# A change to a kernel

A Trainium2 kernel in raw Bass. Each change is traced through the code before it is run; then its result is given, and at the end why.

## The inputs

From the reference program:

~~~python
kernel_name = 'mk_perceiver_d2_seqx_r8_8d0760'
~~~

The reference program's inputs, by name, type and shape:

~~~text
x: float32 [32, 64, 256]
ctx_512: float32 [32, 1601, 64]
L0_xattn_Wq: float32 [256, 256]
L0_xattn_Wkv_expand: float32 [512, 64]
L0_xattn_Wout: float32 [256, 256]
L0_attn_Wq: float32 [256, 256]
L0_attn_bq: float32 [256]
L0_attn_Wk: float32 [256, 256]
L0_attn_bk: float32 [256]
L0_attn_Wv: float32 [256, 256]
L0_attn_bv: float32 [256]
L0_attn_Wo: float32 [256, 256]
L0_attn_bo: float32 [256]
L0_ffn_w1: float32 [1024, 256]
L0_ffn_w2: float32 [256, 1024]
L1_xattn_Wq: float32 [2048, 256]
L1_xattn_w_kc_q: float32 [16, 128, 192]
L1_xattn_w_kc_kv: float32 [16, 128, 64]
L1_xattn_W_qr: float32 [16, 192, 64]
L1_xattn_W_kr: float32 [16, 64, 64]
L1_xattn_Wo: float32 [256, 2048]
L1_attn_Wq: float32 [256, 256]
L1_attn_Wk: float32 [256, 256]
L1_attn_Wv: float32 [256, 256]
L1_attn_Wo: float32 [256, 256]
L1_ffn_gate_w: float32 [16, 256]
L1_ffn_sgate_w: float32 [1, 256]
L1_ffn_w13: float32 [16, 352, 256]
L1_ffn_w2: float32 [16, 256, 176]
L1_ffn_shared_gate_up_w: float32 [1408, 256]
L1_ffn_shared_down_w: float32 [256, 704]
~~~

## The kernel

This version passes the check below. Parts that the changes do not touch are left out, as marked.

~~~python
import math
from contextlib import ExitStack
import numpy as np
import concourse.bass as bass
from concourse import mybir
F32 = mybir.dt.float32
F32R = mybir.dt.float32r
BF16 = mybir.dt.bfloat16
ALU = mybir.AluOpType
ACT = mybir.ActivationFunctionType
AX = mybir.AxisListType
P = 128
B, S, D = 32, 64, 256
NT = B * S // P
DC = D // P
H, DH = 16, 16
# ... lines 17 to 20 left out
SK = 1601
DCX = 64
FF = 1024
# ... lines 24 to 26 left out
class Steps:
    def __init__(self, engine, sem):
        self.engine, self.sem, self.base, self.n = engine, sem, 0, 0
    def start(self, base):
        self.base, self.n = base, 0
    def done(self, instruction):
        instruction.then_inc(self.sem, 1)
        self.n += 1
        self.engine.wait_ge(self.sem, self.base + self.n)
def small_attention(nc, sb, pb, sem, kind, name, w, x_all, const, nth, steps_before):
    ident, mask, head_rows = const["ident"], const["mask"], const["head_rows"]
    G = range(SLOTS)
    before = nth * NT
# ... lines 40 to 48 left out
    prob = [sb(f"{name}_prob{g}", [P, H, S]) for g in G]
    rmax = [sb(f"{name}_rmax{g}", [P, H]) for g in G]
    probT = [sb(f"{name}_probT{g}", [P, NP, P]) for g in G]
    rden = [sb(f"{name}_rden{g}", [P, H]) for g in G]
# ... lines 53 to 78 left out
    s_exp = sem("attention_exp")
# ... lines 80 to 91 left out
    with nc.Block() as block:
# ... lines 93 to 113 left out
        def _(pe):
# ... lines 115 to 117 left out
            def turn_x(r, g):
                pe.wait_ge(s_xn, r * SLOTS + before + g + 1)
                for c in range(DC):
                    last = pe.transpose(front[g][:, c * P:(c + 1) * P], xn[g][:, c * P:(c + 1) * P], ident[:, :])
                last.then_inc(s_xT, 1)
# ... lines 123 to 155 left out
            def scores(r, g):
                pe.wait_ge(s_kTc, r * SLOTS + before + g + 1)
                pe.wait_ge(s_qbd, r * SLOTS + before + g + 1)
                pe.wait_ge(s_x, LEAD + r * SLOTS + before)
                for b in range(2):
                    for h in range(H):
                        c, i = divmod(h, H // 2)
                        last = pe.matmul(score[g][S * b:S * b + S, c, i * S:(i + 1) * S],
                                         qbd[g][:, c, i, b * S:(b + 1) * S], kT[g][:, c, b * S:(b + 1) * S],
                                         start=True, stop=True)
                last.then_inc(s_sc, 1)
            def turn_probs(r, g):
                pe.wait_ge(s_exp, r * SLOTS + before + g + 1)
                for j in range(NP):
                    last = pe.transpose(score[g][:, j // 4, (j % 4) * P:(j % 4 + 1) * P],
                                        prob[g][:, 2 * j:2 * j + 2, :], ident[:, :])
                last.then_inc(s_pT, 1)
            def values(r, g):
                pe.wait_ge(s_pTa, r * SLOTS + before + g + 1)
                pe.wait_ge(s_pTd, r * SLOTS + before + g + 1)
                for b in range(2):
                    for j in range(NP):
                        last = pe.matmul(score[g][S * b:S * b + S, 0, j * VW:(j + 1) * VW],
                                         probT[g][:, j, b * S:(b + 1) * S], vbd[g][:, b, j, :],
                                         start=True, stop=True)
                last.then_inc(s_o, 1)
# ... lines 182 to 193 left out
            with pe.Fori(0, ROUNDS) as r:
                for stage in (turn_x, project, turn_qk, scores, turn_probs, values, turn_heads, out):
# ... lines 196 to 198 left out
        def _(act):
            def keep_xT(r, g):
                act.wait_ge(s_xT, r * SLOTS + before + g + 1)
                act.copy(xnT[g][:, :, :], front[g][:, 0:D]).then_inc(s_xTc, 1)
            def keep_qkv(r, g):
                if kind == "context":
                    act.wait_ge(s_qk, LEAD + r * SLOTS + before + g + 1)
                    act.copy(qk[g][:, :], front[g][:, :]).then_inc(s_qkc, 1)
                if kind != "bias":
# ... lines 208 to 210 left out
                    act.copy(vbd[g][0:S, :, :, 0:DH], v[0:S, :, :, 0, :])
                    act.copy(vbd[g][S:P, :, :, DH:2 * DH], v[S:P, :, :, 1, :]).then_inc(s_vc, 1)
            def keep_kT(r, g):
                act.wait_ge(s_kT, r * SLOTS + before + g + 1)
                act.copy(kT[g][:, :, :], vps[g][:, 0, :]).then_inc(s_kTc, 1)
            def exps(r, g):
                act.wait_ge(s_shift, r * SLOTS + before + g + 1)
                act.activation(prob[g][:, :, :], prob[g][:, :, :], ACT.Exp, scale=DH ** -0.5).then_inc(s_exp, 1)
            def keep_probT(r, g):
                act.wait_ge(s_pT, r * SLOTS + before + g + 1)
                act.copy(probT[g][:, 0:4, :], score[g][:, 0, :]).then_inc(s_pTa, 1)
            def keep_headsT(r, g):
                act.wait_ge(s_oT, r * SLOTS + before + g + 1)
                act.copy(headsT[g][:, :, :], score[g][:, 1, 0:D]).then_inc(s_oTc, 1)
# ... lines 225 to 229 left out
        def _(dve):
# ... lines 231 to 233 left out
            def normalise(r, g):
                x = x_all[:, bass.ds(r * SLOTS + g, 1), :]
                step.done(dve.bn_stats(stats[g][:, :], x))
                dve.memset(mv[g][:, 2:3], 0.0)
                step.done(dve.bn_aggr(mv[g][:, 0:2], stats[g][:, :]))
                dve.tensor_scalar(mv[g][:, 1:2], mv[g][:, 1:2], EPS, None, ALU.add).then_inc(s_var, 1)
                dve.wait_ge(s_rstd, r * SLOTS + before + g + 1)
                dve.tensor_scalar(xn[g][:, :], x, mv[g][:, 0:1], rstd[g][:, 0:1], ALU.subtract, ALU.mult)\
                    .then_inc(s_xn, 1)
            def keep_qkv(r, g):
# ... lines 244 to 246 left out
                if kind == "bias":
                    dve.tensor_tensor(qk[g][:, :], front[g][:, :], w["bqk"][:, :], ALU.add).then_inc(s_qkc, 1)
                    dve.wait_ge(s_v, LEAD + r * SLOTS + before + g + 1)
                    dve.wait_ge(s_one, 3 * SLOTS * (nth + 1))
                    for e in range(2):
                        rows = slice(S * e, S * e + S)
                        for b in range(2):
                            v = vps[g][rows, b, :].rearrange("p (j e d) -> p j e d", e=2, d=DH)[:, :, e, :]
                            bv = w["bv"][rows, :].rearrange("p (j e d) -> p j e d", e=2, d=DH)[:, :, e, :]
                            last = dve.tensor_tensor(vbd[g][rows, b, :, e * DH:(e + 1) * DH], v, bv, ALU.add)
                    last.then_inc(s_vc, 1)
                else:
# ... lines 259 to 264 left out
                    dve.tensor_tensor(qk[g][:, :], t1[g][:, :], t2[g][:, :], ALU.add).then_inc(s_qkc, 1)
# ... lines 266 to 272 left out
            def shift(r, g):
                dve.wait_ge(s_sc, r * SLOTS + before + g + 1)
                sc = score[g][:, :, :].rearrange("p c (i k) -> p (c i) k", k=S)
                step.done(dve.tensor_tensor(prob[g][:, :, :], sc, mask[:, :].unsqueeze(1).broadcast_to([P, H, S]), ALU.add))
                step.done(dve.tensor_reduce(rmax[g][:, :], prob[g][:, :, :], AX.X, ALU.max))
                dve.tensor_tensor(prob[g][:, :, :], prob[g][:, :, :],
# ... lines 279 to 283 left out
            def scale_heads(r, g):
                dve.wait_ge(s_o, r * SLOTS + before + g + 1)
                o = score[g][:, 0, 0:NP * VW].rearrange("p (j v) -> p j v", v=VW)
                rd = rden[g][:, :].rearrange("p (j e) -> p j e", e=2)
                step.done(dve.reciprocal(rd, o[:, :, 2 * DH:VW]))
                dve.tensor_tensor(heads[g][:, :].rearrange("p (j e d) -> p j e d", e=2, d=DH),
                                  o[:, :, 0:2 * DH].rearrange("p j (e d) -> p j e d", d=DH),
                                  rd.unsqueeze(3).broadcast_to([P, NP, 2, DH]), ALU.mult).then_inc(s_on, 1)
            def update_x(r, g):
                dve.wait_ge(s_y, r * SLOTS + before + g + 1)
                x = x_all[:, bass.ds(r * SLOTS + g, 1), :]
                ins = dve.tensor_tensor(x, score[g][:, 0, 0:D].unsqueeze(1), x, ALU.add)
                if kind == "bias":
                    step.done(ins)
                    ins = dve.tensor_tensor(x, x, w["bo"][:, :].unsqueeze(1), ALU.add)
                ins.then_inc(s_x, 1)
            with dve.Fori(0, ROUNDS) as r:
                step.start(r * dve_steps + steps_before)
                for stage in (normalise, keep_qkv, spread_q, shift, keep_probT, scale_heads, update_x):
# ... lines 303 to 306 left out
CH, CK, CQ = 16, 128, 192
HALF = CQ // 2
CP = CH // 2
QW = CP * S
SKP = 1608
KQ = SKP // 4
KC = 402
NKC = SKP // KC
NKT = -(-SK // P)
NSUM = NKT - 1
PIECES = 16
def absorb_weights(nc, sem, a, wbig, mw, wvo):
    with ExitStack() as prep:
# ... lines 320 to 334 left out
        def big(pe, o, n):
            j, c = divmod(n, DC)
            for e in range(2):
                last = pe.matmul(o[:, e * CQ:(e + 1) * CQ], wq[:, 2 * j + e, c * P:(c + 1) * P],
                                 wkcq[:, 2 * j + e, :], start=True, stop=True)
            return last
        def rotated(pe, o, j):
            for cs in range(2):
                for e, tile, rows, cols in ((0, 0, slice(0, P), slice(0, P)), (0, 1, slice(0, 64), slice(P, CQ)),
                                            (1, 1, slice(64, P), slice(P, CQ)), (1, 2, slice(0, P), slice(0, P))):
                    at = (cs * 3 + tile) * DCX
                    last = pe.matmul(o[rows, at:at + DCX], wqrT[:, 2 * j + e, cs, cols], wkrT[:, 2 * j + e, :],
                                     start=True, stop=True)
            return last
        def values(pe, o, j):
            for e in range(2):
                last = pe.matmul(o[DCX * e:DCX * e + DCX, 0:D], wkckv[:, 2 * j + e, :], woT[:, 2 * j + e, :],
                                 start=True, stop=True)
            return last
        jobs = [(big, n, wbig[:, n % DC, n // DC, :], 2 * CQ) for n in range(CP * DC)]
        jobs += [(rotated, j, mw[:, j, :, :, :], 6 * DCX) for j in range(CP)]
        jobs += [(values, j, wvo[:, j, :], D) for j in range(CP)]
        with nc.Block() as block:
# ... lines 358 to 370 left out
            def _(act):
                for n, (_, _, kept, w) in enumerate(jobs):
                    if n % 2 == 1:
                        act.wait_ge(s_made, n + 1)
                        act.copy(kept, bank[n % 8][:, 0:w]).then_inc(s_act, 1)
def context_attention(nc, sb, pb, sem, a, x_all, const):
    ident = const["ident"]
    wbig = sb("cx_wbig", [P, DC, CP, 2 * CQ])
    mw = sb("cx_mw", [P, CP, 2, 3, DCX])
    wvo = sb("cx_wvo", [P, CP, D])
# ... lines 381 to 386 left out
    kr = sb("cx_kr", [DCX, SKP])
    k1 = [sb(f"cx_k1{i}", [P, SKP], F32R) for i in range(2)]
    k2 = [sb(f"cx_k2{i}", [P, SKP], F32R) for i in range(2)]
    kv = [sb(f"cx_kv{i}", [P, NKT, DCX]) for i in range(2)]
    q1 = [sb(f"cx_q1{i}", [P, 2, CP, S], F32R) for i in range(2)]
    q2 = [sb(f"cx_q2{i}", [P, 2, CP, S], F32R) for i in range(2)]
    qs = sb("cx_qs", [DCX, 2, CP, S])
    stats = sb("cx_stats", [P, 6])
    mv = sb("cx_mv", [P, 3])
    rstd = sb("cx_rstd", [P, 1])
    xn = sb("cx_xn", [P, D])
# ... lines 398 to 404 stand in the diff
    mhalf = sb("cx_mhalf", [P, PIECES // 2, 2])
    nmax = sb("cx_nmax", [P, PIECES // 2])
    nmh = sb("cx_nmh", [P, PIECES // 2], BF16)
    nml = sb("cx_nml", [P, PIECES // 2], BF16)
    rden = sb("cx_rden", [P, QW])
    summed = sb("cx_summed", [P, CP, S])
    heads = sb("cx_heads", [P, CP, 2, S])
    mx = [pb(f"cx_mx{i}", [P, 2, 512]) for i in range(2)]
    st = [pb(f"cx_st{e}", [P, 512]) for e in range(2)]
    av = pb("cx_av", [P, 512])
    misc = pb("cx_misc", [P, 512])
# ... lines 416 to 422 left out
    s_k1 = sem("cx_kh_kept")
    s_k2 = sem("cx_k2_kept")
# ... lines 425 to 443 left out
    s_rowk = sem("cx_max_row_kept")
    s_st = sem("cx_scores")
    s_exp = sem("cx_exp")
    s_av = sem("cx_values_added")
    s_acc = [sem("cx_even_sum"), sem("cx_odd_sum")]
    s_sum = sem("cx_denominators")
    s_rcp = sem("cx_reciprocals")
    s_avk = sem("cx_summed_kept")
    s_hd = sem("cx_heads_scaled")
    s_out = sem("cx_out")
    s_x = sem("cx_x_updated")
# ... lines 455 to 465 stand in the diff
        with engine.Fori(0, NT - 2) as t:
            batch(2 * t + 1, t, 1, True, True)
            batch(2 * t + 2, t + 1, 0, True, True)
        batch(B - 3, NT - 2, 1, True, True)
        batch(B - 2, NT - 1, 0, False, True)
        batch(B - 1, NT - 1, 1, False, False)
    def is_first(n):
        return isinstance(n, int) and n == 0
    with nc.Block() as block:
        @block.sync
        def _(sp):
# ... lines 477 to 480 left out
            with sp.Fori(1, B) as n:
                sp.wait_ge(s_kr, n * NKC)
                fetch(n)
        @block.gpsimd
        def _(pool):
            def rotate(n, c):
                cols = slice(c * KC, (c + 1) * KC)
                if c == 0:
                    pool.wait_ge(s_ctx, 32 * n + 32)
                pool.tensor_tensor(ctx[:, cols], ctx[:, cols], kcos[:, cols], ALU.mult)
                pool.tensor_tensor(ctxr[:, cols], ctxr[:, cols], ksin[:, cols], ALU.mult).then_inc(s_rope, 1)
            def root(t):
                pool.wait_ge(s_var, t + 1)
                pool.tensor_tensor(rstd[:, :], mv[:, 1:2], const["minus_half"][:, 0:1], ALU.pow).then_inc(s_rstd, 1)
            def add(n, kt):
                rows = slice(0, nk(kt))
                pool.wait_ge(s_exp, n * 2 * NKT + 2 * kt + 1)
                if kt == 1:
                    pool.wait_ge(s_sum, n)
# ... lines 500 to 506 stand in the diff
                    pool.memset(k2[i][DCX:P, :].bitcast(F32), 0.0).then_inc(s_set, 1)
                    pool.memset(q2[i][DCX:P, :, :, :].bitcast(F32), 0.0).then_inc(s_set, 1)
                pool.wait_ge(s_set, 4)
                for i in range(2):
                    pool.memset(k2[i][DCX:DCX + 1, :].bitcast(F32), 1.0).then_inc(s_set, 1)
                pool.wait_ge(s_set, 6)
                root(0)
                for n in range(2):
                    for c in range(NKC):
                        rotate(n, c)
# ... lines 517 to 528 stand in the diff
            def turn_keys(n, q):
                pe.wait_ge(s_kr, (n + 1) * NKC)
                if q == 1:
                    pe.wait_ge(s_kv, 2 * n + 1)
                for kt in range(8 * q, min(8 * q + 8, NKT)):
                    o, keys = misc[0:nk(kt), (kt % 8) * DCX:(kt % 8 + 1) * DCX], kr[:, kt * P:kt * P + nk(kt)]
                    if kt == 8 * q:
                        pe.matmul(o, keys, ident[0:DCX, 0:DCX], start=True, stop=True)
                    else:
                        last = pe.transpose(o, keys, ident[0:DCX, 0:DCX])
                last.then_inc(s_kt, 1)
            def turn_x(t):
                pe.wait_ge(s_xn, t + 1)
                if not is_first(t):
                    pe.wait_ge(s_mr, 2 * t * PIECES)
                for c in range(DC):
                    last = pe.transpose(mx[0][:, 0, c * P:(c + 1) * P], xn[:, c * P:(c + 1) * P], ident[:, :])
                last.then_inc(s_xT, 1)
            def big(t, j):
                if j == 0:
                    pe.wait_ge(s_xTc, t + 1)
                if j >= 2:
                    pe.wait_ge(s_rot, t * CP + j - 1)
# ... lines 552 to 557 left out
            def effective(t, j):
                pe.wait_ge(s_rot, t * CP + j + 1)
                at = (j % 4) * P
                for cs in range(2):
                    for i in range(2):
                        for e in range(2):
                            tile = (0, 2)[e] if i == 0 else 1
                            rows = slice(0, P) if i == 0 else slice(64 * e, 64 * e + 64)
                            last = pe.matmul(mx[j // 4][DCX * e:DCX * e + DCX, 1, at:at + P],
# ... lines 567 to 578 stand in the diff
                    pe.wait_ge(s_kl, n + 1)
                    pe.wait_ge(s_k2, n + 1)
                    if e == 0:
                        pe.wait_ge(s_q1a, 2 * t + 2)
                        pe.wait_ge(s_q2a, 2 * t + 2)
                    else:
                        pe.wait_ge(s_q1b, t + 1)
                        pe.wait_ge(s_q2b, t + 1)
                if not (is_first(n) and i < 2):
                    pe.wait_ge(s_mr, n * PIECES + max(i - 1, 0))
                q = q1[e][:, :, :, :].rearrange("p e j s -> p (e j s)")[:, (i // 2) * P:(i // 2 + 1) * P]
                for h in range(2):
                    lo = (2 * b + h) * KQ
                    last = pe.matmul(mx[b][:, h, 0:KQ], q, k1[e][:, lo:lo + KQ], start=True, stop=True)
                last.then_inc(s_mx, 1)
            def max_rows(n, p):
                if p == 0:
                    pe.wait_ge(s_nm, n + 1)
                    pe.wait_ge(s_kv, 2 * n + 2)
                else:
                    pe.wait_ge(s_rowk, 2 * n + 1)
                for i in range(4):
                    for part, (w, lo) in enumerate(((nmh, True), (nml, False))):
# ... lines 602 to 618 stand in the diff
                    pe.wait_ge(s_kv, 2 * n + 2)
                    if not is_first(n):
# ... lines 621 to 627 stand in the diff
                    pe.wait_ge(s_acc[p], (n + 1) * NSUM)
                pe.wait_ge(s_rowk, min(2 * n + 4, 2 * B) if isinstance(n, int) else 2 * n + 4)
                for p in range(2):
                    last = pe.matmul(misc[DCX * p:DCX * p + DCX, :], ones[:, :], acc[p][:, :], start=True, stop=True)
                last.then_inc(s_sum, 1)
            def out(t):
                pe.wait_ge(s_hd, 2 * t + 2)
                for j in range(CP):
                    last = pe.matmul(misc[:, 0:D], heads[:, j, :, :], wvo[:, j, :],
                                     start=(j == 0), stop=(j == CP - 1))
                last.then_inc(s_out, 1)
            def before():
                pe.wait_ge(s_set, 6)
                pe.wait_ge(s_one, 1)
# ... lines 642 to 690 stand in the diff
                    if not isinstance(n, int) or n >= 2:
                        act.wait_ge(s_av, (n - 1) * NKT)
                    act.copy(kv[e][:, 0:8, :], misc[:, :]).then_inc(s_kv, 1)
                else:
                    m = nk(NKT - 1)
                    act.copy(kv[e][:, 8:NKT - 1, :], misc[:, 0:(NKT - 9) * DCX])
                    act.copy(kv[e][0:m, NKT - 1, :], misc[0:m, (NKT - 9) * DCX:(NKT - 8) * DCX]).then_inc(s_kv, 1)
            def keep_x(t):
                act.wait_ge(s_xT, t + 1)
                act.copy(xnT[:, :, :], mx[0][:, 0, 0:D]).then_inc(s_xTc, 1)
            def keep_queries(t, g):
                act.wait_ge(s_eff, t * CP + 4 * g + 4)
                if g == 0 and not is_first(t):
                    act.wait_ge(s_st, (2 * t - 1) * 2 * NKT)
                    act.wait_ge(s_q2b, t)
                for e in range(2):
                    q = mx[g][DCX * e:DCX * e + DCX, 1, :].rearrange("p (j b s) -> p j b s", b=2, s=S)
                    for up in range(2):
                        act.copy(q1[0][DCX * up:DCX * up + DCX, e, 4 * g:4 * g + 4, :], q[:, :, 0, :])
                    last = act.copy(qs[:, e, 4 * g:4 * g + 4, :], q[:, :, 1, :])
                last.then_inc(s_q1a, 1)
            def odd_queries(t):
                if not is_first(t):
                    act.wait_ge(s_st, 2 * t * 2 * NKT)
                for up in range(2):
                    last = act.copy(q1[1][DCX * up:DCX * up + DCX, :, :, :], qs[:, :, :, :])
                last.then_inc(s_q1b, 1)
            def exps(n, kt):
# ... lines 719 to 729 stand in the diff
            def keep_summed(n):
                act.wait_ge(s_av, (n + 1) * NKT)
                if not is_first(n):
                    act.wait_ge(s_hd, n)
# ... lines 734 to 740 stand in the diff
                for g in range(2):
                    keep_queries(0, g)
# ... lines 743 to 765 stand in the diff
            def sum_keys(n, c):
                cols = slice(c * KC, (c + 1) * KC)
                dve.wait_ge(s_rope, n * NKC + c + 1)
                if c == 0 and not is_first(n):
                    dve.wait_ge(s_k2, n)
                    dve.wait_ge(s_kt, 2 * n)
                    dve.wait_ge(s_kl, n)
                dve.tensor_tensor(kr[:, cols], ctx[:, cols], ctxr[:, cols], ALU.add).then_inc(s_kr, 1)
            def keep_kl(n, e):
                dve.wait_ge(s_k1, n + 1)
                dve.wait_ge(s_kr, (n + 1) * NKC)
                dve.tensor_tensor(k1[e][DCX:P, :], kr[:, :], k1[e][0:DCX, :].bitcast(F32), ALU.subtract)\
                    .then_inc(s_kl, 1)
            def normalise(t, base):
                step.start(base)
# ... lines 781 to 784 left out
                dve.tensor_scalar(mv[:, 1:2], mv[:, 1:2], EPS, None, ALU.add).then_inc(s_var, 1)
                dve.wait_ge(s_rstd, t + 1)
                if not is_first(t):
                    dve.wait_ge(s_xT, t)
                dve.tensor_scalar(xn[:, :], x, mv[:, 0:1], rstd[:, 0:1], ALU.subtract, ALU.mult).then_inc(s_xn, 1)
            def rotate(t, j):
                dve.wait_ge(s_big, t * CP + j + 1)
                if j >= 2:
                    dve.wait_ge(s_eff, t * CP + j - 1)
                q = mx[j % 2][:, 0, 0:3 * P].rearrange("p (m b s) -> p m b s", b=2, s=S)
                for cs in range(2):
                    last = dve.tensor_tensor(turn[j % 2][:, cs, :, :, :], q,
                                             tab[:, cs, :, :].unsqueeze(2).broadcast_to([P, 3, 2, S]), ALU.mult)
                last.then_inc(s_rot, 1)
            def split(t, g):
                dve.wait_ge(s_q1a, 2 * t + g + 1)
                for e in range(2):
                    q = mx[g][DCX * e:DCX * e + DCX, 1, :].rearrange("p (j b s) -> p j b s", b=2, s=S)
                    last = dve.tensor_tensor(q2[0][0:DCX, e, 4 * g:4 * g + 4, :], q[:, :, 0, :],
                                             q1[0][0:DCX, e, 4 * g:4 * g + 4, :].bitcast(F32), ALU.subtract)
                last.then_inc(s_q2a, 1)
            def odd_queries(t):
                dve.wait_ge(s_q1b, t + 1)
                dve.tensor_tensor(q2[1][0:DCX, :, :, :], qs[:, :, :, :], q1[1][0:DCX, :, :, :].bitcast(F32),
                                  ALU.subtract).then_inc(s_q2b, 1)
            def reduce_max(n, i):
                dve.wait_ge(s_mx, n * PIECES + i + 1)
                dve.tensor_reduce(mhalf[:, i // 2, i % 2:i % 2 + 1], mx[i % 2][:, :, 0:KQ], AX.XY, ALU.max)\
                    .then_inc(s_mr, 1)
            def negate_max(n, base):
                step.start(base)
                dve.wait_ge(s_mr, (n + 1) * PIECES)
                step.done(dve.tensor_reduce(nmax[:, :], mhalf[:, :, :], AX.X, ALU.max, negate=True))
                step.done(dve.tensor_copy(nmh[:, :], nmax[:, :]))
                dve.tensor_tensor(nml[:, :], nmax[:, :], nmh[:, :], ALU.subtract).then_inc(s_nm, 1)
            def add(n, kt):
                rows = slice(0, nk(kt))
                dve.wait_ge(s_exp, n * 2 * NKT + 2 * kt + 2)
                if kt == 1:
                    dve.wait_ge(s_sum, n)
# ... lines 825 to 836 stand in the diff
            def update_x(t):
                dve.wait_ge(s_out, t + 1)
                x = x_all[:, bass.ds(t, 1), :]
                dve.tensor_tensor(x, misc[:, 0:D].unsqueeze(1), x, ALU.add).then_inc(s_x, 1)
            def before():
                dve.memset(ones[:, :], 1.0)
                dve.tensor_copy(identb[:, :], ident[:, :]).then_inc(s_one, 1)
                normalise(0, 0)
                for c in range(NKC):
                    sum_keys(0, c)
                keep_kl(0, 0)
                for j in range(CP):
                    rotate(0, j)
                    if j == 5:
                        split(0, 0)
                split(0, 1)
                for c in range(NKC):
                    sum_keys(1, c)
                for i in range(PIECES):
                    reduce_max(0, i)
                negate_max(0, 2)
# ... lines 858 to 890 stand in the diff
    f = np.float32
    a["cx_wq"] = inp["L1_xattn_Wq"].reshape(CH, CK, D).transpose(1, 0, 2)
    odd = np.concatenate([np.arange(P, CQ), np.arange(P)])
    wkcq = inp["L1_xattn_w_kc_q"].transpose(1, 0, 2)
    a["cx_wkcq"] = np.stack([wkcq[:, 0::2], wkcq[:, 1::2][:, :, odd]], axis=2).reshape(CK, CH, CQ)
    wqr = inp["L1_xattn_W_qr"]
# ... lines 897 to 916 left out
def quantise_rows(dve, step, rows, q_out, amax, inv, back, tmp):
    step.done(dve.tensor_reduce(amax, rows, AX.X, ALU.max, apply_absolute_value=True))
    step.done(dve.tensor_scalar(amax, amax, 1e-5, None, ALU.max))
    dve.tensor_scalar(back, amax, 1.0 / 127.0, None, ALU.mult)
    step.done(dve.reciprocal(inv, amax))
    step.done(dve.tensor_scalar(inv, inv, 127.0, None, ALU.mult))
    step.done(dve.tensor_scalar(tmp, rows, inv, ROUND, ALU.mult, ALU.add))
    step.done(dve.tensor_scalar(tmp, tmp, ROUND, 127.0, ALU.subtract, ALU.min))
    return dve.tensor_scalar(q_out, tmp, -128.0, None, ALU.max)
def quantised_mlp(nc, sb, pb, sem, a, x_all, const):
# ... lines 927 to 929 left out
    FC = FF // P
# ... lines 931 to 935 left out
    with ExitStack() as prep:
# ... lines 937 to 944 left out
        q1 = psb("f0_q1", [P, FC, D], BF16)
        q2 = psb("f0_q2", [P, DC, FF], BF16)
# ... lines 947 to 956 left out
        with nc.Block() as block:
            @block.vector
            def _(dve):
# ... lines 960 to 962 left out
                for w, q, lo, n, width in ((w1, q1, 0, FC, D), (w2, q2, FC, DC, FF)):
                    sc, rc = asum[:, lo:lo + n], rec[:, lo:lo + n]
                    step.done(dve.tensor_reduce(sc, w[:, :, :], AX.X, ALU.add, apply_absolute_value=True))
                    step.done(dve.tensor_scalar(sc, sc, 1.0 / width, 1e-5, ALU.mult, ALU.max))
                    step.done(dve.reciprocal(rc, sc))
                    step.done(dve.tensor_tensor(w[:, :, :], w[:, :, :], rc.unsqueeze(2).broadcast_to([P, n, width]),
                                                ALU.mult))
                    step.done(dve.tensor_scalar(w[:, :, :], w[:, :, :], ROUND, ROUND, ALU.add, ALU.subtract))
# ... lines 971 to 981 left out
            def _(pe):
                pe.wait_ge(s_q1, 1)
                for i in range(FC):
                    for c in range(DC):
                        pe.transpose(w1ps[:, c, i * P:(i + 1) * P], q1[:, i, c * P:(c + 1) * P], identb[:, :])
                        pe.transpose(w2ps[:, i, c * P:(c + 1) * P], q2[:, c, i * P:(i + 1) * P], identb[:, :])
# ... lines 988 to 1023 left out
    with nc.Block() as block:
# ... lines 1025 to 1062 left out
        def _(act):
            def keep_y1T(r, g):
                act.wait_ge(s_y1T, r * SLOTS + g + 1)
                act.copy(y1T[g][:, :, :], front[g][:, 0:P].bitcast(BF16)).then_inc(s_y1Tc, 1)
# ... lines 1067 to 1069 left out
            def keep_y2T(r, g):
                act.wait_ge(s_y2T, r * SLOTS + g + 1)
                act.copy(y2T[g][:, :, :], turned[g][:, :, :]).then_inc(s_y2Tc, 1)
# ... lines 1073 to 1077 left out
        def _(dve):
            step = Steps(dve, s_dve)
            dve.sem_inc(s_x, LEAD)
            def normalise(r, g):
                x = x_all[:, bass.ds(r * SLOTS + g, 1), :]
                step.done(dve.bn_stats(stats[g][:, :], x))
                dve.memset(mv[g][:, 2:3], 0.0)
                step.done(dve.bn_aggr(mv[g][:, 0:2], stats[g][:, :]))
                dve.tensor_scalar(mv[g][:, 1:2], mv[g][:, 1:2], EPS, None, ALU.add).then_inc(s_var, 1)
                dve.wait_ge(s_rstd, r * SLOTS + g + 1)
                step.done(dve.tensor_scalar(xn[g][:, :], x, mv[g][:, 0:1], rstd[g][:, 0:1], ALU.subtract, ALU.mult))
                quantise_rows(dve, step, xn[g][:, :], y1[g][:, :], amax[g][:, 0:1], inv[g][:, 0:1], back[g][:, 0:1],
                              tmp[g][:, 0:D]).then_inc(s_y1, 1)
# ... lines 1091 to 1098 left out
            def update_x(r, g):
                dve.wait_ge(s_down, r * SLOTS + g + 1)
                x = x_all[:, bass.ds(r * SLOTS + g, 1), :]
                step.done(dve.scalar_tensor_tensor(out=tmp[g][:, 0:D], in0=front[g][:, 0:D], scalar=back[g][:, 1:2],
                                                   in1=s2row[:, :], op0=ALU.mult, op1=ALU.mult))
                dve.tensor_tensor(x, tmp[g][:, 0:D].unsqueeze(1), x, ALU.add).then_inc(s_x, 1)
            with dve.Fori(0, ROUNDS) as r:
                step.start(r * dve_steps)
                for stage in (normalise, hidden, quantise_hidden, update_x):
# ... lines 1108 to 1114 left out
def experts_mlp(nc, sb, pb, sem, a, x_all, const):
# ... lines 1116 to 1120 left out
    before = sb("moe_before", [P, E, E])
# ... lines 1122 to 1134 left out
    RING = 3
# ... lines 1136 to 1141 left out
    acc = pb("moe_acc", [P, 512])
# ... lines 1143 to 1174 left out
    with nc.Block() as block:
# ... lines 1176 to 1187 left out
        def _(pe):
            pe.sem_inc(s_turn, LEAD)
            def turn_x(t, g):
                pe.wait_ge(s_xn, t + 1)
                for c in range(DC):
                    last = pe.transpose(front[:, c * P:(c + 1) * P], xn[g][:, c * P:(c + 1) * P], ident[:, :])
                last.then_inc(s_xT, 1)
# ... lines 1195 to 1200 left out
            def gate_up(t, g, e):
                if e >= RING:
                    pe.wait_ge(s_hid, LEAD + t * NE + e - RING + 1)
# ... lines 1204 to 1248 left out
        def _(act):
            act.sem_inc(s_turnc, LEAD)
            def keep_xT(t, g):
                act.wait_ge(s_xT, t + 1)
                act.copy(xnT[g][:, :, :], front[:, 0:D]).then_inc(s_xTc, 1)
            def router_exp(t, g):
# ... lines 1255 to 1257 left out
                act.activation(rw[g][:, E:E + 1], logit[g][:, E:E + 1], ACT.Exp, scale=-1.0).then_inc(s_rx, 1)
            def silus(t, e):
                act.wait_ge(s_gu, t * NE + e + 1)
                act.activation(silu[e % RING][:, :], gu[e % RING][:, 0:FE], ACT.Silu).then_inc(s_silu, 1)
# ... lines 1262 to 1283 left out
        def _(dve):
# ... lines 1285 to 1287 left out
            def normalise(t, g):
                x = x_all[:, bass.ds(t, 1), :]
                step.done(dve.bn_stats(stats[g][:, :], x))
                dve.memset(mv[g][:, 2:3], 0.0)
                step.done(dve.bn_aggr(mv[g][:, 0:2], stats[g][:, :]))
                dve.tensor_scalar(mv[g][:, 1:2], mv[g][:, 1:2], EPS, None, ALU.add).then_inc(s_var, 1)
                dve.wait_ge(s_rstd, t + 1)
                dve.tensor_scalar(xn[g][:, :], x, mv[g][:, 0:1], rstd[g][:, 0:1], ALU.subtract, ALU.mult)\
                    .then_inc(s_xn, 1)
# ... lines 1297 to 1324 left out
            def update_x(t):
                dve.wait_ge(s_acc, t + 1)
                x = x_all[:, bass.ds(t, 1), :]
                dve.tensor_tensor(x, acc[:, 0:D].unsqueeze(1), x, ALU.add).then_inc(s_x, 1)
# ... lines 1329 to 1377 left out
            def sb(name, shape, dt=F32):
                return stack.enter_context(nc.sbuf_tensor(name, shape, dt))
# ... lines 1380 to 1382 left out
        sb, _ = holder(whole)
# ... lines 1384 to 1436 left out
def _layout(inp):
    f = np.float32
    def rows(m):
# ... lines 1440 to 1479 left out
~~~

## The check

Each version is built for the chip and then run in the instruction-level simulator with its race detector on. The run must end, and the outputs must be finite and agree with the reference within bounds. A version can fail by a data race, a semaphore race, a deadlock, NaN or inf, wrong values, a read of memory that it has not written, or a refusal by the build. The simulator fills memory that was never written with NaN and refuses most reads of bytes that still belong to an earlier tile. The race detector takes semaphore waits and drains, with what follows from them, as order. Queue order serves between TensorE's matmuls and transposes, except in the row-tile case below; on another engine it does not order a compute instruction's write after an earlier compute instruction's read, whatever the distance. It also counts as data races, when nothing orders them, two engines on one PSUM bank and 32-partition quadrant, reads included; two matmuls from different row tiles of one tiling mode into one bank and quadrant; and two Pool instructions in which different Q7 cores both read or both write the same 16 partitions, the cores being counted from each operand's start partition. A wait on an engine's compute instruction covers its earlier compute instructions. Most reads of SBUF or PSUM bytes last written under another tensor's name are refused, padding included.

## Change 1, to the kernel above

~~~diff
--- before.py
+++ after.py
@@ -398,7 +398,7 @@
     xnT = sb("cx_xnT", [P, DC, P])
     turn = [sb(f"cx_turn{i}", [P, 2, 3, 2, S]) for i in range(2)]
     RING = 3
-    prob = [sb(f"cx_prob{i}", [P, 2, QW]) for i in range(RING)]
+    prob = [sb(f"cx_prob{i}", [P, 2, QW]) for i in range(RING + 1)]
     acc = [sb(f"cx_acc{e}", [P, QW]) for e in range(2)]
     ones = sb("cx_ones", [P, DCX])
     identb = sb("cx_identb", [P, P], BF16)
@@ -455,11 +455,17 @@
     s_dve = sem("cx_dve_step")
     def nk(kt):
         return min(P, SK - kt * P)
-    ROWS_AT = NKT - 2
-    def pieces(e, kt):
-        start = 5 if e else 2
-        first = lambda k: min(max(0, -(-(k - start) * PIECES // (ROWS_AT - start))), PIECES)
-        return range(first(kt), first(kt + 1))
+    HEADS_AT = 2
+    OUT_AT = 4
+    TURN_AT = 6
+    ROWS_AT = NKT - 3
+    SUM_AT = (8, 9, 11, 12)
+    def pieces(e, kt, third):
+        start, end = 3 * (5 if e else 3), 3 * ROWS_AT
+        first = lambda k: min(max(0, -(-(k - start) * PIECES // (end - start))), PIECES)
+        return range(first(3 * kt + third), first(3 * kt + third + 1))
+    def slot(kt):
+        return kt % RING if kt < NKT - 1 else RING
     def batches(engine, before, batch):
         before()
         batch(0, 0, 0, True, True)
@@ -500,7 +506,7 @@
                 else:
                     pool.wait_ge(s_acc[0], n * NSUM + kt - 1)
                 sofar = prob[0][rows, 0, :] if kt == 1 else acc[0][rows, :]
-                pool.tensor_tensor(acc[0][rows, :], sofar, prob[kt % RING][rows, 0, :], ALU.add)\
+                pool.tensor_tensor(acc[0][rows, :], sofar, prob[slot(kt)][rows, 0, :], ALU.add)\
                     .then_inc(s_acc[0], 1)
             def before():
                 for i in range(2):
@@ -517,12 +523,10 @@
             def batch(n, t, e, more, next):
                 for kt in range(1, NKT):
                     add(n, kt)
-                    if more and kt % 3 == 1 and kt >= 4:
-                        rotate(n + 2, kt // 3 - 1)
-                    if more and e == 0 and kt == 9:
+                    if more and kt % 2 == 1 and 3 <= kt < 3 + 2 * NKC:
+                        rotate(n + 2, kt // 2 - 1)
+                    if more and e == 0 and kt == ROWS_AT:
                         root(t + 1)
-                if more:
-                    rotate(n + 2, NKC - 1)
             batches(pool, before, batch)
         @block.tensor
         def _(pe):
@@ -567,12 +571,11 @@
                                              mw[rows, j, cs, tile, :], turn[j % 2][rows, cs, tile, :, :],
                                              start=(cs == 0 and i == 0), stop=(cs == 1 and i == 1))
                 last.then_inc(s_eff, 1)
-            def queries(t, kt):
-                for j in range(2 * kt, 2 * kt + 2):
-                    if 0 <= j - 2:
-                        effective(t, j - 2)
-                    if j < CP:
-                        big(t, j)
+            def queries(t, j):
+                if 2 <= j < CP + 2:
+                    effective(t, j - 2)
+                if j < CP:
+                    big(t, j)
             def max_scores(t, n, e, i):
                 b = i % 2
                 if i == 0:
@@ -602,17 +605,16 @@
                         last = pe.matmul(misc[0:1, i * P:(i + 1) * P], w[:, 4 * p + i:4 * p + i + 1], identb[:, :],
                                          start=(part == 0), stop=(part == 1))
                 last.then_inc(s_row, 1)
-            def scores(n, e, kt):
+            def scores(n, e, kt, p):
                 keys = slice(kt * P, kt * P + nk(kt))
-                for p in range(2):
-                    g = 2 * kt + p
-                    if not (is_first(n) and g < 2):
-                        pe.wait_ge(s_exp, n * 2 * NKT + g - 1)
-                    if g == 0:
-                        pe.wait_ge(s_rowk, 2 * n + 2)
-                    pe.matmul(st[p][0:nk(kt), :], k1[e][:, keys], q1[e][:, p, :, :], start=True, stop=False)
-                    pe.matmul(st[p][0:nk(kt), :], k2[e][:, keys], q2[e][:, p, :, :], start=False, stop=True)\
-                        .then_inc(s_st, 1)
+                g = 2 * kt + p
+                if not (is_first(n) and g < 2):
+                    pe.wait_ge(s_exp, n * 2 * NKT + g - 1)
+                if g == 0:
+                    pe.wait_ge(s_rowk, 2 * n + 2)
+                pe.matmul(st[p][0:nk(kt), :], k1[e][:, keys], q1[e][:, p, :, :], start=True, stop=False)
+                pe.matmul(st[p][0:nk(kt), :], k2[e][:, keys], q2[e][:, p, :, :], start=False, stop=True)\
+                    .then_inc(s_st, 1)
             def values(n, e, kt):
                 pe.wait_ge(s_exp, n * 2 * NKT + 2 * kt + 2)
                 if kt == 0:
@@ -621,7 +623,7 @@
                         pe.wait_ge(s_avk, n)
                 for p in range(2):
                     last = pe.matmul(av[DCX * p:DCX * p + DCX, :], kv[e][0:nk(kt), kt, :],
-                                     prob[kt % RING][0:nk(kt), p, :], start=(kt == 0), stop=(kt == NKT - 1))
+                                     prob[slot(kt)][0:nk(kt), p, :], start=(kt == 0), stop=(kt == NKT - 1))
                 last.then_inc(s_av, 1)
             def denominators(n):
                 for p in range(2):
@@ -642,49 +644,53 @@
                 turn_keys(0, 0)
                 turn_keys(0, 1)
                 turn_x(0)
-                for kt in range(CP // 2 + 1):
-                    queries(0, kt)
+                for j in range(CP + 2):
+                    queries(0, j)
                 for i in range(PIECES):
                     max_scores(0, 0, 0, i)
                 max_rows(0, 0)
                 max_rows(0, 1)
+                scores(0, 0, 0, 0)
+                scores(0, 0, 0, 1)
             def batch(n, t, e, more, next):
-                if more and e == 1:
-                    turn_x(t + 1)
-                scores(n, e, 0)
                 for kt in range(NKT):
-                    if kt + 1 < NKT:
-                        scores(n, e, kt + 1)
+                    if kt == 0 and more and e == 1:
+                        turn_x(t + 1)
+                    for third in range(3):
+                        if third == 2:
+                            values(n, e, kt)
+                        elif kt + 1 < NKT:
+                            scores(n, e, kt + 1, third)
+                        elif next:
+                            scores(n + 1, 1 - e, 0, third)
+                        if more and e == 1 and third < 2 and kt <= CP // 2:
+                            queries(t + 1, 2 * kt + third)
+                        if next:
+                            for i in pieces(e, kt, third):
+                                max_scores(t + e, n + 1, 1 - e, i)
                     if kt == 0 and not is_first(n):
                         denominators(n - 1)
-                    if more and e == 1 and kt <= CP // 2:
-                        queries(t + 1, kt)
-                    if next:
-                        for i in pieces(e, kt):
-                            max_scores(t + e, n + 1, 1 - e, i)
-                        if kt >= ROWS_AT:
-                            max_rows(n + 1, kt - ROWS_AT)
-                    values(n, e, kt)
-                    if kt == 2 and e == 0 and not is_first(n):
+                    if kt == OUT_AT and e == 0 and not is_first(n):
                         out(t - 1)
-                    if kt in (3, 4) and next:
-                        if kt == 3 and not is_first(n):
+                    if kt in (TURN_AT, TURN_AT + 1) and next:
+                        if kt == TURN_AT and not is_first(n):
                             if e == 0:
                                 pe.wait_ge(s_x, t)
                             else:
                                 pe.wait_ge(s_hd, n)
-                        turn_keys(n + 1, kt - 3)
+                        turn_keys(n + 1, kt - TURN_AT)
+                    if kt in (ROWS_AT, ROWS_AT + 1) and next:
+                        max_rows(n + 1, kt - ROWS_AT)
             batches(pe, before, batch)
             denominators(B - 1)
             out(NT - 1)
         @block.scalar
         def _(act):
-            def keep_keys(n, e):
+            def keep_keys(n, e, k, s_k):
                 act.wait_ge(s_kr, (n + 1) * NKC)
                 if not isinstance(n, int) or n >= 2:
                     act.wait_ge(s_st, (n - 1) * 2 * NKT)
-                act.copy(k1[e][0:DCX, :], kr[:, :]).then_inc(s_k1, 1)
-                act.copy(k2[e][0:DCX, :], kr[:, :]).then_inc(s_k2, 1)
+                act.copy(k[e][0:DCX, :], kr[:, :]).then_inc(s_k, 1)
             def keep_kv(n, e, q):
                 act.wait_ge(s_kt, 2 * n + q + 1)
                 if q == 0:
@@ -719,11 +725,17 @@
                 rows = slice(0, nk(kt))
                 for p in range(2):
                     act.wait_ge(s_st, n * 2 * NKT + 2 * kt + p + 1)
-                    if p == 0 and not (is_first(n) and kt < RING):
-                        act.wait_ge(s_av, n * NKT + max(kt - RING + 1, 0))
+                    if p == 0 and not (is_first(n) and (kt < RING or kt == NKT - 1)):
+                        if kt == NKT - 1:
+                            use, m = n - 1, NKT - 1
+                        elif kt < RING:
+                            use, m = n - 1, NKT - 1 - RING + kt
+                        else:
+                            use, m = n, kt - RING
+                        act.wait_ge(s_av, use * NKT + m + 1)
                         for s in s_acc:
-                            act.wait_ge(s, n * NSUM + (max(kt - RING, 1) if kt >= RING else 0))
-                    act.activation(prob[kt % RING][rows, p, :], st[p][rows, :], ACT.Exp).then_inc(s_exp, 1)
+                            act.wait_ge(s, use * NSUM + max(m, 1))
+                    act.activation(prob[slot(kt)][rows, p, :], st[p][rows, :], ACT.Exp).then_inc(s_exp, 1)
             def keep_rows(n, e, p):
                 act.wait_ge(s_row, 2 * n + p + 1)
                 act.copy(q2[e][DCX:DCX + 1, p, :, :], misc[0:1, :]).then_inc(s_rowk, 1)
@@ -734,7 +746,8 @@
                 act.copy(summed[:, :, :], av[:, :]).then_inc(s_avk, 1)
             def before():
                 act.wait_ge(s_set, 6)
-                keep_keys(0, 0)
+                keep_keys(0, 0, k1, s_k1)
+                keep_keys(0, 0, k2, s_k2)
                 keep_kv(0, 0, 0)
                 keep_kv(0, 0, 1)
                 keep_x(0)
@@ -743,23 +756,26 @@
                 keep_rows(0, 0, 0)
                 keep_rows(0, 0, 1)
             def batch(n, t, e, more, next):
-                if more and e == 1:
-                    keep_x(t + 1)
                 for kt in range(NKT):
                     exps(n, kt)
+                    if kt == 0 and not is_first(n):
+                        keep_summed(n - 1)
+                    if kt == 0 and more and e == 1:
+                        keep_x(t + 1)
                     if kt == 0 and e == 0:
                         odd_queries(t)
+                    if kt == 0 and next:
+                        keep_keys(n + 1, 1 - e, k1, s_k1)
                     if kt == 1 and next:
-                        keep_keys(n + 1, 1 - e)
-                    if kt in (3, 4):
-                        if next:
-                            keep_kv(n + 1, 1 - e, kt - 3)
-                    if kt in (3, 4) and more and e == 1:
-                        keep_queries(t + 1, kt - 3)
-                    if kt >= ROWS_AT and next:
+                        keep_keys(n + 1, 1 - e, k2, s_k2)
+                    if kt in (3, 5) and more and e == 1:
+                        keep_queries(t + 1, (kt - 3) // 2)
+                    if kt in (TURN_AT, TURN_AT + 1) and next:
+                        keep_kv(n + 1, 1 - e, kt - TURN_AT)
+                    if kt in (ROWS_AT, ROWS_AT + 1) and next:
                         keep_rows(n + 1, 1 - e, kt - ROWS_AT)
-                keep_summed(n)
             batches(act, before, batch)
+            keep_summed(B - 1)
         @block.vector
         def _(dve):
             step = Steps(dve, s_dve)
@@ -825,12 +841,14 @@
                 else:
                     dve.wait_ge(s_acc[1], n * NSUM + kt - 1)
                 sofar = prob[0][rows, 1, :] if kt == 1 else acc[1][rows, :]
-                dve.tensor_tensor(acc[1][rows, :], sofar, prob[kt % RING][rows, 1, :], ALU.add)\
+                dve.tensor_tensor(acc[1][rows, :], sofar, prob[slot(kt)][rows, 1, :], ALU.add)\
                     .then_inc(s_acc[1], 1)
+            def invert(n, half):
+                dve.wait_ge(s_sum, n + 1)
+                cols = slice(half * QW // 2, (half + 1) * QW // 2)
+                dve.reciprocal(rden[:, cols], misc[:, cols]).then_inc(s_rcp, 1)
             def scale_heads(n, e):
-                dve.wait_ge(s_sum, n + 1)
-                dve.reciprocal(rden[:, :], misc[:, :]).then_inc(s_rcp, 1)
-                dve.wait_ge(s_rcp, n + 1)
+                dve.wait_ge(s_rcp, 2 * n + 2)
                 dve.wait_ge(s_avk, n + 1)
                 dve.tensor_tensor(heads[:, :, e, :], summed[:, :, :], rden[:, :].rearrange("p (j s) -> p j s", s=S),
                                   ALU.mult).then_inc(s_hd, 1)
@@ -858,33 +876,35 @@
             def batch(n, t, e, more, next):
                 base = 4 + 6 * t + (4 if e else 0)
                 for kt in range(NKT):
+                    for third in range(3):
+                        if third == 1 and kt:
+                            add(n, kt)
+                        if third < 2 and more and e == 1 and kt < CP // 2:
+                            rotate(t + 1, 2 * kt + third)
+                        if next:
+                            for i in pieces(e, kt, third):
+                                reduce_max(n + 1, i)
                     if kt == 0 and e == 0:
                         odd_queries(t)
-                    if more and e == 1 and kt < CP // 2:
-                        rotate(t + 1, 2 * kt)
-                        rotate(t + 1, 2 * kt + 1)
-                    if kt == 1 and not is_first(n):
-                        scale_heads(n - 1, 1 - e)
-                    if kt:
-                        add(n, kt)
                     if kt == 1 and next:
                         keep_kl(n + 1, 1 - e)
-                    if kt == 3 and e == 0 and not is_first(n):
+                    if kt in (HEADS_AT, HEADS_AT + 1) and not is_first(n):
+                        invert(n - 1, kt - HEADS_AT)
+                        if kt == HEADS_AT + 1:
+                            scale_heads(n - 1, 1 - e)
+                    if kt in (3, 5) and more and e == 1:
+                        split(t + 1, (kt - 3) // 2)
+                    if kt == OUT_AT + 1 and e == 0 and not is_first(n):
                         update_x(t - 1)
-                    if kt in (3, 4) and more and e == 1:
-                        split(t + 1, kt - 3)
-                    if next:
-                        for i in pieces(e, kt):
-                            reduce_max(n + 1, i)
-                    if more and kt % 2 == 1 and kt >= 5 and kt < ROWS_AT:
-                        sum_keys(n + 2, (kt - 5) // 2)
-                    if more and e == 0 and kt == 8:
-                        normalise(t + 1, base)
+                    if more and kt in SUM_AT:
+                        sum_keys(n + 2, SUM_AT.index(kt))
+                    if more and e == 0 and kt == ROWS_AT:
+                        normalise(t + 1, base + (2 if next else 0))
                     if next and kt == ROWS_AT - 1:
-                        negate_max(n + 1, base + (2 if e == 0 and more else 0))
-                if more:
-                    sum_keys(n + 2, NKC - 1)
+                        negate_max(n + 1, base)
             batches(dve, before, batch)
+            invert(B - 1, 0)
+            invert(B - 1, 1)
             scale_heads(B - 1, 1)
             update_x(NT - 1)
 def context_layout(inp, a, rows, spread):
~~~

### Trace

1. The diff, hunk by hunk.
- `prob`: 3 to 4 SBUF buffers of [128, 2, 512] fp32, 4096 bytes per partition more.
- Constants: `HEADS_AT`, `OUT_AT`, `TURN_AT`, `ROWS_AT` (11 to 10), `SUM_AT`; `pieces` works in thirds; `slot(kt)` is new.
- Pool: `slot(kt)` in `add`; `rotate` at kt 3, 5, 7, 9; `root` at kt 10.
- PE helpers: `queries` takes one j, `scores` one p, `values` uses `slot`.
- PE `before` and `batch`: scores(n+1, kt 0) moves into batch n; turn_x, out, turn_keys and max_rows move (banks `mx`, `st`, `av`, `misc`).
- Act: `keep_keys` is split over `s_k1` and `s_k2`; new waits in `exps`; `keep_summed` is one batch late; `keep_queries` at kt 3 and 5.
- DVE: `invert` in halves (`s_rcp` counts 2 per batch), and `batch` is reordered around thirds, with `split` at kt 3 and 5.

2. Constants. SK = 1601 gives NKT = 13 and NSUM = 12; CP = 8, NKC = 4, PIECES = 16, ROWS_AT = 10. Slots are kt % 3 for kt 0..11, and slot 3 for kt 12. `prob` grows from 12288 to 16384 bytes. The largest printed tensors (wbig 24576, mw 12288, k1 and k2 25728, q1 and q2 16384) leave wide room under about 208 KiB, though part of the list is left out. The growth is small.

3. Does `exps` free each `prob` slot properly? For kt = 0, 1, 2, m = 9, 10, 11 of batch n-1, in slots 0, 1, 2. The wait is `s_av >= (n-1)*13 + m + 1`, plus `s_acc >= (n-1)*12 + m`. For kt = 3, m = 0 and `max(m, 1)` waits for add 1, the reader of both `prob[0]` and `prob[1]`. For kt = 12, m = 12 of batch n-1. In batch 0, kt 0, 1, 2 and 12 are first uses. These waits match every reader.

4. Does the earlier scores(n+1, 0) overwrite `st`? At kt = 12, p = 0, g = 0 waits for `s_exp >= 26(n+1) - 1`, which is exp (n, 12, 0), the last reader of `st[0]`. p = 1 waits for 26(n+1). `s_rowk >= 2n + 4` comes from keep_rows at Act kt 10 and 11, which precede exps(n, 12). This closes.

5. The `misc` bank. denominators(n-1) runs at PE kt 0 after `s_rowk >= 2n + 2`. The two `invert` reads and `scale_heads` follow at DVE kt 2 and 3. `out(t-1)` waits for `s_hd >= 2t`. `turn_keys` waits for `s_x >= t` or `s_hd >= n`, both behind the inverts on DVE. `max_rows` waits for `s_kv >= 2n + 4`. No overlap appears.

6. Step counts on `s_dve`. For e = 0, negate_max at kt 9 takes base + 2 and normalise at kt 10 takes the next two; for e = 1, negate_max starts at base 4 + 6t + 4. The total is 6 per pair, as before.

7. Batch 0 in the new order. `pieces(0, ...)` has start 9 and end 30, so piece 0 is at kt 3, third 0. max_scores(0, 1, 1, 0) needs `s_kl >= 2`, `s_k2 >= 2`, `s_q1b >= 1` and `s_q2b >= 1`. Act supplies k1 at kt 0, k2 at kt 1 and odd_queries at kt 0; DVE supplies odd_queries at kt 0 and keep_kl at kt 1. All precede DVE kt 3. The last piece is at kt 9, third 2, before negate_max. sum_keys(2, 0) at kt 8 needs `s_kt >= 4`, given by turn_keys at PE kt 6 and 7. Batch 0 proceeds.

8. Batch 1 (n = 1, t = 0, e = 1, more and next true), up to kt 4. turn_x(1) waits for `s_mr >= 32`, met by batch 0. PE issues queries j = 0..9 over kt 0..4, thirds 0 and 1; effective(1, 7) is j = 9 at kt 4, third 1. DVE rotates j = 0..7 over kt 0..3. keep_queries(1, 0) on Act at kt 3 needs `s_eff >= 12`, which effective(1, 3) at j = 5 gives. split(1, 0) at DVE kt 3 brings `s_q2a` to 3. Nothing blocks so far.

9. Where do the pieces start for e = 1? `start, end = 3 * (5 if e else 3), 3 * ROWS_AT` gives 15 and 30. first(15) = 0 and first(16) = -(-16 // 15) = 2. So at kt 5, third 0, `pieces` is range(0, 2): pieces 0 and 1.

10. What does piece 0 need on PE? The call is `max_scores(t + e, n + 1, 1 - e, i)` = max_scores(1, 2, 0, 0). With e = 0 inside, it executes `pe.wait_ge(s_q1a, 2 * t + 2)` and `pe.wait_ge(s_q2a, 2 * t + 2)`, both for 4. `s_q1a` reaches 4 by keep_queries(1, 1) on Act after exps(1, 5), which is reachable: scores(1, 5) were issued at PE kt 4, values(1, 2) is done, and add 2 is done.

11. Who takes `s_q2a` from 3 to 4? Its increment is `last.then_inc(s_q2a, 1)` in `split`: two calls in `before`, split(1, 0) at kt 3, then split(1, 1) at DVE kt 5, under `if kt in (3, 5) and more and e == 1`. That line stands after the whole `for third in range(3)` loop of kt 5.

12. Does DVE get there? At kt 5, third 0, the loop runs `for i in pieces(e, kt, third): reduce_max(n + 1, i)`, so reduce_max(2, 0) with `dve.wait_ge(s_mx, n * PIECES + i + 1)` = 33. `before` and batch 0 gave 32 `s_mx` increments; the 33rd is by max_scores(1, 2, 0, 0), which waits for `s_q2a >= 4`. That comes only from split(1, 1), behind reduce_max in DVE's own queue. The cycle is closed: DVE waits for PE, PE waits for DVE. The old code had the same start kt 5, but ran `split` at kt 3 and 4, ahead of its pieces.

13. Could another path raise `s_q2a`? odd_queries uses `s_q2b`, and no printed Act or Pool line increments `s_q2a`. Act can finish keep_queries(1, 1), and no engine then frees DVE. The batch with e = 1 does this in every schedule.

14. Remaining places. Can `invert(n, 0)` overwrite `rden` while scale_heads(n-1) reads it? DVE waits for `s_sum >= n + 1`, and PE reaches denominators(n) only after `s_hd` or `s_x` in batch n, so it is ordered. keep_summed(n-1) waits for `s_hd >= n - 1` and precedes values(n, 0) through `s_avk`. Pool's rotate(n+2) waits for `s_ctx` at c = 0, and `root` at kt 10 meets normalise at DVE kt 10 without a cycle.

15. Weighing. No race was found in the work executed before batch 1, kt 5. The circular wait on `s_mx` 33 and `s_q2a` 4 is certain and independent of timing. The forecast is that the run stops in batch 1, with PE and DVE waiting for each other.

Verdict before the run: it deadlocks (chance of passing: 3 in 100).

### Result

The version deadlocked.

~~~text
DeadlockException: Deadlock detected!
simulate(): machine quiescent with 7 timeline(s) still parked — deadlock:
  Core 0: PE waits for DVE, DVE waits for PE.
  The program has branches, so an instruction said to be still to come may never run.
  Core 0: PE is stuck at I-8085 (FusedRegOps, just before kernel.py:595): cx_even_q2_kept (Sem173) is 3 and must be >= 4. DVE I-5297 (TensorTensor, kernel.py:819) adds 1 on each pass of its loop, and DVE is stuck in that loop at I-5312; 3 more instructions would add to it.
  Core 0: DVE is stuck at I-5312 (TensorReduce, kernel.py:828): cx_max_scores (Sem176) is 32 and must be >= 33. PE I-2760 (Matmult, kernel.py:595) would add 1, but comes 2 instructions after I-8085, where PE is stuck; 63 more instructions would add to it.
  Core 0: PL is stuck at I-1791 (RegisterAlu, just before kernel.py:509): cx_exp (Sem182) is 39 and must be >= 41. ACT I-4153 (Activation, kernel.py:738) adds 1 on each pass of its loop, and ACT is stuck in that loop at I-4298; 129 more instructions would add to it.
  Core 0: ACT is stuck at I-4298 (Activation, kernel.py:738): cx_scores (Sem181) is 39 and must be >= 40. PE I-2520 (Matmult, kernel.py:616) adds 1 on each pass of its loop, and PE is stuck in that loop at I-8085; 127 more instructions would add to it.
  Core 0: SP is stuck at I-8073 (FusedRegOps, just before kernel.py:484): cx_keys_summed (Sem158) is 12 and must be >= 16. DVE I-5402 (TensorTensor, kernel.py:789) would add 1, but comes 44 instructions after I-5312, where DVE is stuck; 11 more instructions would add to it.
~~~

## Trying a fix

Steps 9 to 13 already find this fault. PE's `cx_even_q2_kept` at 3 of 4 is step 11's `s_q2a`, and DVE's `cx_max_scores` at 32 of 33 is step 12's `s_mx`; Pool, Act and SP only wait behind them. The repair must put split(1, 1) ahead of piece 0 on DVE.

~~~diff
--- before.py
+++ after.py
@@ -893,6 +893,6 @@
                         if kt == HEADS_AT + 1:
                             scale_heads(n - 1, 1 - e)
-                    if kt in (3, 5) and more and e == 1:
-                        split(t + 1, (kt - 3) // 2)
+                    if kt in (3, 4) and more and e == 1:
+                        split(t + 1, kt - 3)
                     if kt == OUT_AT + 1 and e == 0 and not is_first(n):
                         update_x(t - 1)
~~~

split(t+1, 1) now ends DVE kt 4. It waits for keep_queries at Act kt 5, after exps(n, 5), which need scores(n, 5) from PE kt 4, values(n, 2) and add 2. None of these needs DVE kt 5. Then `s_q2a` reaches 4 before reduce_max(2, 0). Queues, counts and space stay otherwise equal. The risk is a later race or wait that the deadlock hid; tracing kt 6 to 12 and the last batches found none. Chance of passing: 85 in 100.

The patched version passed the check.

The run confirms that `split(t + 1, kt - 3)` at DVE kt 4 breaks the cycle and that no second fault was hidden behind it; the patched version was not run on a chip. The patch cures the fault. It gives up one part of the change, the later `split`: DVE now waits at the end of kt 4 for `keep_queries`, which Act still issues at kt 5. The pieces and the other stages keep their places.

## Why change 1 failed

The rule that decides the case is that a wait in an in-order queue holds back every later instruction of that queue, producers included. It comes from the code's own waits together with the strict FIFO that the Trainium skill on TensorE gives for VectorE. Before the change the pieces of an `e == 1` batch also started at kt 5, but both splits stood at kt 3 and 4, ahead of them. A chip would hang too: the Trainium skill on debugging hangs lists unsatisfiable semaphore waits as a cause.

The trace in hindsight. Steps 9 to 12 decided it, and they hold. Side errors:
- Step 6, "negate_max at kt 9 takes base + 2": the call is `negate_max(n + 1, base)`; it starts at base and ends at base + 2, where normalise starts.
- Step 7, "The last piece is at kt 9, third 2": for e = 0, first(28) = 15 and first(29) = 16, so piece 15 is at third 1.
- Step 14, "only after `s_hd` or `s_x` in batch n": batch 31 has `next` False and so no such wait; denominators(31) is ordered by `s_acc[1]` >= 32 * 12, since DVE's adds follow `scale_heads`.

The failing run settles that batch 0 completes and that Act gets past `keep_queries(1, 1)`. The patched version leaves the `prob` slots, `misc` and the step counts as the change has them, and it passes.

To carry over. When a software-pipelined schedule is moved in an in-order queue, compare the trip and position of each producer (here the last `split`) with the first consumer piece on the other engine, and check that no wait on that consumer's output stands before the producer.
